# A change to a kernel

A Trainium2 kernel in raw Bass. Each change is traced through the code before it is run; then its result is given, and at the end why.

## The inputs

From the reference program:

~~~python
kernel_name = 'mk_gps_d1_gnn_r8_2c2934'
~~~

The reference program's inputs, by name, type and shape:

~~~text
x: float32 [1250, 1024]
src: int32 [40000]
dst: int32 [40000]
edge_type_8: int32 [40000]
L0_gnn_weight: float32 [8, 1024, 1024]
L0_gnn_root: float32 [1024, 1024]
L0_gnn_bias: float32 [1024]
L0_gnn_w_gate: float32 [2048, 1024]
L0_gnn_b_gate: float32 [1024]
L0_mix_Wq: float32 [1024, 1024]
L0_mix_Wk: float32 [1024, 1024]
L0_mix_Wv: float32 [1024, 1024]
L0_mix_Wg: float32 [1024, 1024]
L0_mix_bg: float32 [1024]
L0_mix_Wo: float32 [1024, 1024]
L0_ffn_W_f: float32 [1024, 2048]
L0_ffn_b_f: float32 [1024]
L0_ffn_W_i: float32 [1024, 2048]
L0_ffn_b_i: float32 [1024]
L0_ffn_W_o: float32 [1024, 2048]
L0_ffn_b_o: float32 [1024]
L0_ffn_W_c: float32 [1024, 2048]
L0_ffn_b_c: float32 [1024]
~~~

## The kernel

This version passes the check below. Parts that the changes do not touch are left out, as marked.

~~~python
from contextlib import ExitStack
import concourse.bass as bass
from concourse import mybir
F32 = mybir.dt.float32
F32R = mybir.dt.float32r
BF16 = mybir.dt.bfloat16
I16 = mybir.dt.int16
I32 = mybir.dt.int32
ALU = mybir.AluOpType
ACT = mybir.ActivationFunctionType
AX = mybir.AxisListType
N = 1250
D = 1024
E = 40000
R = 8
T = 10
K = D // 128
H = 512
HEAD = 64
PAIRS = D // (2 * HEAD)
GRAN = 4
# ... lines 22 to 29 left out
COLS_OF = [40, 23, 21, 19, 18, 17, 16, 15, 14, 12]
# ... lines 31 to 34 left out
HALF_R = R // 2
# ... lines 36 to 39 left out
U_SEMS, TH_SEMS = 6, 2
# ... lines 41 to 49 left out
Y_, R_, V_, K_, X_, G_, Q_, O_, C_, I_, T_, F_, AL_, BE_, GA_, DE_ = range(16)
SEVEN = list(range(HALF_R))
# ... lines 52 to 59 stand in the diff
                                 (G_, 0), (G_, 1), (Q_, 0), (Q_, 1), (O_, 0), (O_, 1), (C_, 0), (C_, 1))]
STAGE += [(k, 0, h) for h in range(2) for k in (I_, T_, F_)]
STAGES = len(STAGE)
# ... lines 63 to 65 left out
def stage_of(kind, h, r=0):
# ... lines 67 to 69 left out
UNIT = [(s, 5 * p + m) for m in range(3) for p in range(2) for s in range(2)]
UNIT += [(s, 5 * p + m) for s in range(2) for p in range(2) for m in (3, 4)]
UNIT += [(s, i) for s in range(2, STAGES) for i in range(units_of(s))]
UNITS = len(UNIT)
POS = {u: q for q, u in enumerate(UNIT)}
LAST = [max(POS[s, i] for i in range(units_of(s))) for s in range(STAGES)]
FIRST = [min(POS[s, i] for i in range(units_of(s))) for s in range(STAGES)]
KIND = [STAGE[s][0] for s, _ in UNIT]
BLOCK_UNITS = LAST[BLOCK_STAGES - 1] + 1
def half_of(q):
    return divmod(UNIT[q][1], 5)
def follows(q):
    return KIND[q] == GA_ or (KIND[q] in (AL_, BE_) and half_of(q)[0] == 1)
def seeded_unit(q):
    return KIND[q] == BE_ and half_of(q)[0] == 0
# ... lines 85 to 91 stand in the diff
for _q in range(UNITS):
    if KIND[_q] not in BLOCKED:
# ... lines 94 to 101 left out
SEEDS_TO = [sum(KIND[p] in BLOCKED and seeded_unit(p) for p in range(q + 1)) for q in range(BLOCK_UNITS)]
SEEDS = SEEDS_TO[-1]
OUT_RING = 4
def unit_of(kind, r, p, m):
    return POS[STAGE.index((kind, r, 0)), 5 * p + m]
def relation_of(q):
    r = STAGE[UNIT[q][0]][1]
# ... lines 109 to 122 stand in the diff
    n = MADE_AT[q]
    return 16 * sum(counted(p) for p in MADE[n % OUT_RING:n + 1:OUT_RING])
# ... lines 125 to 145 stand in the diff
    for (_g, _n), _o in zip(SUM_ORDER.get(STAGE[_s][0], ()), SUM_BESIDE.get(STAGE[_s][0], ())):
        SUMS_AT.setdefault(FIRST[_s - 1] + _o, []).append((_s, _g, _n))
def sums_to(s, g, n):
# ... lines 149 to 191 stand in the diff
    return min(128, N - t * 128)
def in_res(q):
    kind, _, h = STAGE[UNIT[q][0]]
    return kind in IN_RES or (kind == C_ and h == 1)
STORED = (Y_, R_, V_, X_, G_, O_, F_, C_)
def stores_to(q):
    return sum(in_res(p) and KIND[p] in STORED for p in range(q % 3, q + 1, 3))
def side(t):
    first = t // 5 * HALF_N + SIDE_FROM[t % 5]
    return slice(first, first + SIDES[t % 5])
# ... lines 202 to 208 stand in the diff
    n = COLS + 2 * T * h
    return K * SUMS_FROM[h] + (j - COLS * h) * (K * (SUMS_TO[h] - SUMS_FROM[h])) // n
# ... lines 211 to 229 left out
        self.sem, self.n = sem, 0
# ... lines 231 to 235 left out
def build(nc, x, src, dst, edge_type, weight, root, bias, w_gate, b_gate, Wq, Wk, Wv, Wg, bg, Wo,
          W_iT, b_i, W_oT, b_o, W_cT, b_c, out):
    with ExitStack() as ctx:
        def sem(name):
            return ctx.enter_context(nc.semaphore(name))
        def dram(name, shape, dt=F32):
            return nc.dram_tensor(name, shape, dt).ap()
        xn_d = dram("xn_d", [N, D])
        o_d = dram("o_d", [N, D])
# ... lines 245 to 251 stand in the diff
        v_d = dram("v_d", [N, D])
        zx_d = dram("zx_d", [N, D])
        g_d = dram("g_d", [N, D])
# ... lines 255 to 268 left out
        def at(offset, name, shape, dt=F32):
# ... lines 270 to 289 left out
        aThi = put("aThi", [128, K, N], F32R)
        aTlo = put("aTlo", [128, K, N], F32R)
        aTraw = at(top[0] - up(4 * K * N), "aTraw", [128, K, N])
        aThraw = at(top[0] - 2 * up(4 * K * N), "aThraw", [128, K, N])
        Whi = put("Whi", [128, 2, K, H], F32R)
        Wlo = put("Wlo", [128, 2, K, H], F32R)
        Wraw = at(top[0] - 8 * K * H, "Wraw", [128, 2, K, H])
        Whraw = at(top[0] - 16 * K * H, "Whraw", [128, 2, K, H])
# ... lines 298 to 364 left out
        A = at(M + 18432, "A", [128, T, H])
# ... lines 366 to 371 left out
        acc = ctx.enter_context(nc.psum_tensor("acc", [128, 5, H], F32))
# ... lines 373 to 375 left out
        def turned_rows(w):
            return tp[:, :, :].rearrange("p h (b n) -> p (h b) n", n=128)[:, :, 0:w]
        w_raw = [sem(f"w_raw{i}") for i in range(2 * GRAN)]
        w_hi, w_lo, prod = sem("w_hi"), sem("w_lo"), sem("prod")
        evac_a, evac_v = sem("evac_a"), sem("evac_v")
# ... lines 381 to 384 left out
        xn_st = [sem(f"xn_st{i}") for i in range(XS)]
# ... lines 386 to 392 stand in the diff
        key_made, key_st, keys_in, ranked, held_made, tabled = (
# ... lines 394 to 420 left out
        kept_st = o_in + c_in
# ... lines 422 to 431 stand in the diff
        right_made = cell = sem("right_made_cell")
        a_hi = u_hi = sem("a_hi_u_hi")
# ... lines 434 to 443 stand in the diff
                 C_: w_gate[0:D, :], I_: W_iT, T_: W_cT, F_: W_oT}[kind]
            return a[:, half(h)]
        bias_of = {R_: bias, X_: b_gate, G_: bg, I_: b_i, T_: b_c, F_: b_o}
        def granule(a, n):
            s, g = divmod(n, GRAN)
            return a[:, s % 2, 2 * g:2 * g + 2, :]
        def load_beside(q):
            s, i = UNIT[q]
            if s < BLOCK_STAGES:
                return LOAD_AT.get(q, ())
            n = GRAN * (s + 1) + q - FIRST[s]
            return range(n, n + 1) if s + 1 < STAGES and q - FIRST[s] < GRAN else range(0)
        def split_beside(q):
            s, i = UNIT[q]
            if s < BLOCK_STAGES:
# ... lines 459 to 464 stand in the diff
        def made_in(q):
            return made[0:SIDES[half_of(q)[1]], MADE_AT[q] % OUT_RING, :]
        def bank(q):
            return acc[0:SIDES[half_of(q)[1]], BANK[q], :]
# ... lines 469 to 549 left out
        def _(sp):
            def load_w(n):
                s, g = divmod(n, GRAN)
                if s >= 2:
                    sp.wait_ge(prod, free_at(s - 2, g))
                kind, r, _ = STAGE[s]
                def fetch(a, of):
                    sp.dma_start(granule(a, n), of.rearrange("(b p) n -> p b n", p=128)).then_inc(w_raw[n % (2 * GRAN)], 16)
# ... lines 558 to 600 stand in the diff
                wait_made_stored(sp, of)
# ... lines 602 to 608 stand in the diff
            def load_x(t):
                sp.dma_start(xr[0:SIDES[t % 5], t % XS, :], x[side(t), :]).then_inc(x_in[t % XS], 16)
            def load_quarters(to, of, t, done):
                for a in range(4):
                    part = to[32 * a:32 * a + 32, :].rearrange("p (m f) -> p m f", f=QUARTER)
                    cols = slice(a * QUARTER, (a + 1) * QUARTER)
                    if t < T - 1:
                        sp.dma_start(part, blocks(of[rows(t), cols])).then_inc(done, 16)
                    else:
                        sp.dma_start(part[:, 0:3, :], blocks(of[t * 128:t * 128 + 96, cols])).then_inc(done, 16)
# ... lines 619 to 705 left out
            def store_o(g, last):
                sp.wait_ge(gated, reads_to(12 + 4 * g + (3 if last else 1)))
                cols = slice(3 * QUARTER, D) if last else slice(0, 3 * QUARTER)
                sp.dma_start(o_d[g * 384:g * 384 + 384, cols].rearrange("(t p) n -> p t n", p=128),
                             og[:, 3 * g:3 * g + 3, cols]).then_inc(rows_st, 16)
                if g == 2:
                    sp.dma_start(o_d[rows(T - 1), cols], og[0:width(T - 1), T - 1, cols]).then_inc(rows_st, 16)
# ... lines 713 to 719 stand in the diff
            def load_xs(h, t):
                n = T * h + t
                if n >= 2:
                    wait_evicted(sp, place(O_, (n - 2) // T, (n - 2) % T))
                else:
                    wait_evicted(sp, LAST[stage_of(G_, 1)])
                sp.dma_start(bias_sb[0:width(t), t % 2, :], xs_d[rows(t), half(h)]).then_inc(xs_in[t % 2], 16)
            def store_th(t):
                sp.wait_ge(th_made, t + 1)
                done = th_st[t % TH_SEMS]
                for a in range(4):
                    part = tx[32 * a:32 * a + 32, t % 2, :].rearrange("p (m f) -> p m f", f=QUARTER)
                    cols = slice(a * QUARTER, (a + 1) * QUARTER)
# ... lines 733 to 739 left out
            def load_c(n):
# ... lines 741 to 748 left out
                wait_stored(sp, place(O_, h, t))
# ... lines 750 to 754 left out
            def store_x1n(t):
                sp.wait_ge(ln2_done, 2 * (t + 1))
# ... lines 757 to 763 stand in the diff
                    sp.wait_ge(x1_turned, t - 1)
# ... lines 765 to 820 left out
            def x_rows(t):
                sp.wait_ge(ln_done, with_halves(t))
                sp.dma_start(xn_d[side(t), :], xnb[0:SIDES[t % 5], t % XS, :]).then_inc(xn_st[t % XS], 16)
                sp.wait_ge(xs_made, t + 1)
                sp.dma_start(xs_d[side(t), :], xr[0:SIDES[t % 5], t % XS, :]).then_inc(xs_st[t % XS], 16)
            def next_x(t):
                sp.wait_ge(xs_st[t % XS], 16 * (t // XS + 1))
# ... lines 828 to 833 stand in the diff
                    next_x(LN_AT[q] - 2)
# ... lines 835 to 848 stand in the diff
                    if q + 2 < BLOCK_UNITS and loads_part(q + 2) and not seeded_unit(q + 2):
# ... lines 850 to 860 left out
                    if q == edge_at(41, 0)[0]:
# ... lines 862 to 870 stand in the diff
                        load_g(0, 0)
# ... lines 872 to 889 left out
                    for h2 in range(2):
                        for t in range(T):
                            if q == place(C_, h2, t) - 1:
# ... lines 893 to 900 stand in the diff
                        store_x1(UNIT[q - 1][1])
                if x1_turn(q + 1) is not None:
                    load_x1n(x1_turn(q + 1))
# ... lines 904 to 913 stand in the diff
            for i in range(XS):
# ... lines 915 to 919 left out
        def _(pe):
# ... lines 921 to 971 left out
            def beside(q, k):
                s, i = UNIT[q]
# ... lines 974 to 980 stand in the diff
                if q and k == 5 and KIND[q - 1] == Q_:
# ... lines 982 to 998 left out
            for q in range(UNITS):
# ... lines 1000 to 1030 left out
                for k in range(K):
# ... lines 1032 to 1051 left out
                    elif q != FINAL:
                        to = acc[0:width(i), q % 3, :]
# ... lines 1054 to 1059 left out
                for e, c in enumerate(FINAL_PARTS):
# ... lines 1061 to 1065 left out
                    mm.then_inc(prod, 1)
        @block.scalar
        def _(act):
            def hi_w(n):
# ... lines 1070 to 1079 stand in the diff
                    act.wait_ge(prod, free_at(s - 2, g))
                nc.scalar.copy(granule(Whi, n), granule(Wraw, n)).then_inc(w_hi, 1)
            def keep_x(t):
# ... lines 1083 to 1105 stand in the diff
                if BEFORE[q] is not None:
                    wait_evicted(act, BEFORE[q])
                wait_part(act, q)
                nc.scalar.mul(bank(q), made_in(q), -1.0).then_inc(seeded, 1)
            def evict_made(q):
                wait_made_free(act, q)
                act.wait_ge(prod, q + 1)
                nc.scalar.copy(made_in(q), bank(q)).then_inc(evac_a, 1)
# ... lines 1114 to 1143 left out
            def load_tx(t):
# ... lines 1145 to 1148 left out
                for a in range(4):
                    part = tx[32 * a:32 * a + 32, t % 2, :].rearrange("p (m f) -> p m f", f=QUARTER)
                    cols, done = slice(a * QUARTER, (a + 1) * QUARTER), tx_in[t % 2]
# ... lines 1152 to 1165 left out
            def normalize_x1(t):
                act.wait_ge(ln2_ready, t + 1)
# ... lines 1168 to 1174 stand in the diff
                for to, of in ((lnb[0:w, t % 2, :], res[0:w, place(C_, 1, t) % 3, :]), (A[0:w, t, :], A[0:w, t, :])):
                    nc.scalar.activation(to, of, ACT.Identity, bias=scale[:, 3:4], scale=scale[:, 1:2]
                                         ).then_inc(ln2_done, 1)
            def gate_function(q):
                s, i = UNIT[q]
                kind, _, h = STAGE[s]
# ... lines 1181 to 1221 left out
            for q in range(UNITS + 1):
                if q == place(Q_, 0, 0):
                    general_sums()
                for k in range(K):
                    if q and k == 0 and by_act(q - 1):
                        if q > BLOCK_UNITS:
                            evict(q - 1)
                        elif seeded_unit(q - 1):
# ... lines 1230 to 1238 stand in the diff
                    if q and k == 1 and KIND[q - 1] in (G_, I_, T_, F_):
# ... lines 1240 to 1245 left out
                    if q == UNITS:
# ... lines 1247 to 1257 stand in the diff
                    if k == 6 and q in TURN_AT and TURN_AT[q] < 5:
# ... lines 1259 to 1277 left out
        def _(dve):
# ... lines 1279 to 1281 left out
                step.wait(dve)
# ... lines 1283 to 1290 stand in the diff
                dve.wait_ge(x_hi, with_halves(t))
# ... lines 1292 to 1330 stand in the diff
                nc.vector.tensor_tensor(kept(q), kept(q), bank(q), ALU.add).then_inc(evac_v, 1)
            def lo_turned(t, hi, count, done):
                dve.wait_ge(hi, count)
                nc.vector.tensor_tensor(aTlo[:, :, rows(t)], aTraw[:, :, rows(t)], aThi[:, :, rows(t)].bitcast(F32),
                                        ALU.subtract).then_inc(done, 1)
            def turn_quarters(of, t, done):
                of = of.rearrange("p (m j f) -> p j m f", m=4, f=32)
                if t < T - 1:
                    nc.vector.transpose(aTraw[:, :, rows(t)], of).then_inc(done, 1)
# ... lines 1340 to 1604 left out
            def elu_high(q):
# ... lines 1606 to 1615 left out
                nc.vector.scalar_tensor_tensor(a, p, 0.0, a, ALU.max, ALU.add).then_inc(evac_v, 1)
            def evict(q):
                s, i = UNIT[q]
                kind, _, h = STAGE[s]
# ... lines 1620 to 1622 left out
                    free_res(dve, q)
# ... lines 1624 to 1630 stand in the diff
                dve.wait_ge(bias_in, 16 * (n + 1))
                if kind == I_:
                    dve.wait_ge(x1_turned, i + 1)
                to = A[0:w, i, :] if kind == I_ else res[0:w, q % 3, :]
                nc.vector.tensor_tensor(to, p, bias_sb[0:w, n % 2, :], ALU.add).then_inc(evac_v, 1)
            def kv_to_sbuf(h):
                dve.wait_ge(kv_done, T * (h + 1))
                both, n = misc[:, 0:260].rearrange("p (m n) -> p m n", n=65), slice(4 * h, 4 * h + 4)
                for e in range(2):
                    own = slice(e * HEAD, (e + 1) * HEAD)
# ... lines 1641 to 1726 left out
            for q in range(UNITS + 1):
                for k in range(K):
                    if k == 0 and q in TURN_O_AT:
                        turn_o(TURN_O_AT[q])
                    if q and k == 0:
# ... lines 1732 to 1734 left out
                        elif kind == BE_ and not by_act(q - 1):
# ... lines 1736 to 1741 stand in the diff
                            make_x1(q - 1)
# ... lines 1743 to 1756 left out
                    if k == 0 and q in LN_AT:
# ... lines 1758 to 1768 stand in the diff
                    for t in range(T):
                        if (q, k) == edge_at(23 + t // 2, 2 + 4 * (t % 2)):
# ... lines 1771 to 1783 left out
                    for h in range(2):
# ... lines 1785 to 1791 left out
                        if (q, k) == edge_at(58 + 15 * h, 2):
# ... lines 1793 to 1801 stand in the diff
                    if q == place(V_, 0, 5) and k == 0:
# ... lines 1803 to 1832 left out
        def _(pool):
# ... lines 1834 to 1837 left out
            def rows_sum(t):
                pool.wait_ge(ln_done, with_halves(t))
                a = xr[0:SIDES[t % 5], t % XS, :]
                nc.gpsimd.tensor_tensor(a, a, xnb[0:SIDES[t % 5], t % XS, :], ALU.add).then_inc(xs_made, 1)
            def add_quarters(s, g, n):
# ... lines 1843 to 1857 stand in the diff
            def edge_codes():
# ... lines 1859 to 1868 left out
            def read_run(i, t):
                pool.indirect_dma_start(
                    runs[:, t, i * RUN:(i + 1) * RUN], None, code_d,
                    bass.IndirectOffsetOnAxis(ap=run_row[:, i, t:t + 1], axis=0),
                    bounds_check=RUN_ROWS - 1, oob_is_err=False).then_inc(runs_in, 16)
            def send_rows(h, t):
                pool.indirect_dma_start(
                    slot_d[h], bass.IndirectOffsetOnAxis(ap=slot[:, h, t:t + 1], axis=0),
                    table[:, h, t, :], None).then_inc(sent[h], 16)
# ... lines 1878 to 1952 left out
                rows_sum(t)
# ... lines 1954 to 1974 stand in the diff
            nc.gpsimd.memset(ring[:, :, :], 0.0).then_inc(zeroed, 1)
# ... lines 1976 to 2013 left out
def kernel(**inputs):
# ... lines 2015 to 2024 left out
    for name in names:
# ... lines 2026 to 2032 left out
        args.append(nc.dram_tensor(f"in_{name}", a.shape, mybir.dt.from_np(a.dtype), kind="ExternalInput").ap())
    args.append(nc.dram_tensor("out_x", [N, D], F32, kind="ExternalOutput").ap())
# ... lines 2035 to 2037 left out
~~~

## The check

Each version is built for the chip and then run in the instruction-level simulator with its race detector on. The run must end, and the outputs must be finite and agree with the reference within bounds. A version can fail by a data race, a semaphore race, a deadlock, NaN or inf, wrong values, a read of memory that it has not written, or a refusal by the build. The simulator fills memory that was never written with NaN and refuses most reads of bytes that still belong to an earlier tile.

## Change 1, to the kernel above

~~~diff
--- before.py
+++ after.py
@@ -52,8 +52,8 @@
 SIDES = (128, 128, 126, 126, 117)
 SIDE_FROM = [sum(SIDES[:m]) for m in range(5)]
 HALF_N = N // 2
-STAGE = [(AL_, r, 0) for r in SEVEN] + [(DE_, r, 0) for r in SEVEN[::2]]
-STAGE += [(k, r, 0) for r in SEVEN for k in (BE_, GA_)]
+STAGE = [(AL_, r, 0) for r in SEVEN] + [(k, r, 0) for r in SEVEN for k in (BE_, GA_)]
+STAGE += [(DE_, r, 0) for r in SEVEN[::2]]
 BLOCK_STAGES = len(STAGE)
 STAGE += [(Y_, r, h) for r in range(HALF_R, R) for h in range(2)]
 STAGE += [(k, 0, h) for k, h in ((R_, 0), (R_, 1), (V_, 0), (K_, 0), (V_, 1), (K_, 1), (X_, 0), (X_, 1),
@@ -85,7 +85,9 @@
 def by_act(q):
     if KIND[q] in (BE_, GA_):
         return half_of(q)[0] == 0
-    return KIND[q] in (Y_, V_, AL_, DE_)
+    return KIND[q] in (Y_, V_, AL_)
+def act_reads(q):
+    return by_act(q) or KIND[q] == BE_
 BANK, BEFORE = [], []
 _holder = {}
 _next = 0
@@ -109,14 +111,14 @@
     return r + half_of(q)[0] if KIND[q] == DE_ else r
 def made_by(q):
     r, (p, m) = relation_of(q), half_of(q)
-    return unit_of(DE_, r - r % 2, r % 2, m) if p else unit_of(AL_, r, 0, m)
+    return unit_of(BE_, r, 1, m) if KIND[q] == DE_ else unit_of(AL_, r, 0, m)
 def quadrant(q):
     p = half_of(q)[0]
     return {AL_: (0, 1 - p), DE_: (1, 0), BE_: (1, 0), GA_: (1 - p, 1)}[KIND[q]]
 MADE = [q for q in range(BLOCK_UNITS) if KIND[q] != GA_ or half_of(q)[0] == 0]
 MADE_AT = {q: n for n, q in enumerate(MADE)}
 def loads_part(q):
-    return KIND[q] == BE_
+    return seeded_unit(q) or KIND[q] == DE_
 def stores_made(q):
     return not seeded_unit(q)
 def count_to(counted, q):
@@ -125,21 +127,17 @@
 MADE_STORED = [16 * sum(stores_made(p) for p in MADE[i::OUT_RING]) for i in range(OUT_RING)]
 MADE_LOADED = [16 * sum(loads_part(p) for p in MADE[i::OUT_RING]) for i in range(OUT_RING)]
 KEPT_STORED = 16 * len(SEVEN)
-LEFT_AT = {AL_: (0, 1), DE_: (3, 3), BE_: (2, 0), GA_: (1, 3)}
-AL_LAST, DE_FIRST, BE_FIRST = HALF_R - 1, HALF_R, STAGE.index((BE_, 0, 0))
-BE_LAST, GA_LAST = BLOCK_STAGES - 2, BLOCK_STAGES - 1
-SWAP = [(0, 0, POS[AL_LAST, 4], FIRST[DE_FIRST] + 1, (FIRST[DE_FIRST] + 5, FIRST[DE_FIRST] + 6)),
-        (1, 1, LAST[AL_LAST], FIRST[DE_FIRST] + 5, (FIRST[DE_FIRST] + 9, FIRST[DE_FIRST] + 10)),
-        (2, 3, LAST[BE_FIRST - 1], FIRST[BE_FIRST] + 1, (FIRST[BE_FIRST] + 5, FIRST[BE_FIRST] + 6)),
-        (None, 2, POS[BE_LAST, 4], FIRST[BE_LAST] + 6, (FIRST[GA_LAST], FIRST[GA_LAST] + 1)),
-        (None, 0, LAST[BE_LAST], FIRST[GA_LAST] + 1, (FIRST[GA_LAST] + 5, FIRST[GA_LAST] + 6)),
-        (None, 1, POS[GA_LAST, 4], FIRST[GA_LAST] + 6, (FIRST[GA_LAST] + 8, FIRST[GA_LAST] + 9)),
-        (None, 3, LAST[GA_LAST], BLOCK_UNITS, (BLOCK_UNITS + 1, BLOCK_UNITS + 1))]
-LEFT_FOR = {FIRST[DE_FIRST]: 1, FIRST[BE_FIRST]: 2, POS[BE_FIRST, 5]: 4, FIRST[BE_FIRST + 1]: 6,
-            POS[BE_FIRST + 1, 5]: 8, BLOCK_UNITS: 14, BLOCK_UNITS + 4: 16}
-SUM_ORDER = {DE_: [(0, 1), (1, 1), (0, 2), (1, 2), (2, 1), (3, 1), (0, 3), (1, 3), (2, 2), (3, 2), (2, 3), (3, 3)],
-             BE_: [(0, 1), (1, 1), (0, 2), (1, 2)], GA_: [(0, 1), (1, 1)]}
-SUM_BESIDE = {DE_: (-2, -2, 0, 0, 2, 2, 3, 3, 5, 5, 8, 8), BE_: (2, 2, 3, 4), GA_: (-1, 0)}
+LEFT_AT = {AL_: (0, 1), BE_: (3, 0), GA_: (2, 1), DE_: (3, 3)}
+AL_LAST, BE_FIRST, DE_FIRST = HALF_R - 1, HALF_R, STAGE.index((DE_, 0, 0))
+BE_LAST, GA_LAST = DE_FIRST - 2, DE_FIRST - 1
+SPREAD = [(3, 0, POS[AL_LAST, 4], 35), (3, 3, 0, 37), (2, 1, LAST[AL_LAST], 41), (2, 2, 0, 43)]
+SWAP = [(3, POS[BE_LAST, 4], FIRST[BE_LAST] + 6, FIRST[GA_LAST] + 1),
+        (0, LAST[BE_LAST], FIRST[GA_LAST] + 1, FIRST[GA_LAST] + 6),
+        (2, POS[GA_LAST, 4], FIRST[GA_LAST] + 6, FIRST[DE_FIRST] + 2),
+        (1, LAST[GA_LAST], FIRST[DE_FIRST] + 1, FIRST[DE_FIRST] + 7)]
+LEFT_FOR = {FIRST[BE_FIRST]: 2, FIRST[BE_FIRST + 1]: 4, FIRST[DE_FIRST]: 6, BLOCK_UNITS: 12}
+SUM_ORDER = {BE_: [(0, 1), (1, 1), (0, 2), (1, 2), (0, 3), (1, 3)], GA_: [(0, 1), (1, 1)]}
+SUM_BESIDE = {BE_: (2, 2, 3, 4, 5, 6), GA_: (-1, 0)}
 SUMS_BEFORE = [sum(len(SUM_ORDER.get(STAGE[p][0], ())) for p in range(s)) for s in range(STAGES)]
 SUMS_AT = {}
 for _s in range(BLOCK_STAGES):
@@ -149,43 +147,43 @@
     return SUMS_BEFORE[s] + SUM_ORDER[STAGE[s][0]].index((g, n)) + 1
 def raw_loads(n):
     s, g = divmod(n, GRAN)
-    return {DE_: 4, BE_: 2 - g // 2, GA_: 2 - g // 2}.get(STAGE[s][0], 1)
+    return {BE_: 2, GA_: 2 - g // 2}.get(STAGE[s][0], 1)
 def raw_to(n, loads):
     return 16 * (loads + sum(raw_loads(p) for p in range(n % (2 * GRAN), n, 2 * GRAN)))
 def free_at(s, g):
     if s < BLOCK_STAGES:
         return max(POS[s, 5 * (g // 2) + m] for m in range(5)) + 1
     return LAST[s] + 1
-LOAD_AT = {LAST[0] + 1: list(range(2 * GRAN, 3 * GRAN))}
+LOAD_AT = {POS[0, 4] + 1: [2 * GRAN, 2 * GRAN + 1], LAST[0] + 1: [2 * GRAN + 2, 2 * GRAN + 3]}
 for _g in range(GRAN):
     LOAD_AT.setdefault(FIRST[2] + _g, []).append(3 * GRAN + _g)
 for _s in range(4, BLOCK_STAGES + 1):
     for _g, _o in enumerate((-5, -4, 0, 1)):
         LOAD_AT.setdefault(FIRST[_s - 1] + _o, []).append(GRAN * _s + _g)
-MORE_AT = {}
+FOUR_AT = {}
 for _s in range(BLOCK_STAGES):
-    if STAGE[_s][0] == DE_:
-        for _g, _n, _o in ((0, 1, 0), (1, 1, 0), (0, 2, 3), (1, 2, 3), (2, 1, 5), (3, 1, 5), (2, 2, 8), (3, 2, 9)):
-            MORE_AT.setdefault(FIRST[_s - 1] + _o, []).append((GRAN * _s + _g, _n))
+    if STAGE[_s][0] == BE_:
+        FOUR_AT[FIRST[_s - 1] + 7], FOUR_AT[FIRST[_s - 1] + 8] = (_s, 0), (_s, 1)
 SPLIT_AT = {}
 for _s in range(1, BLOCK_STAGES):
-    _at = {AL_: (3, 5, 6, 8), DE_: (7, 8, 12, 13), BE_: (5, 6, 7, 8), GA_: (2, 3, 5, 6), Y_: (2, 3, 5, 6)}[STAGE[_s + 1][0]]
+    _at = {AL_: (3, 5, 6, 8), BE_: (7, 8, 11, 12), GA_: (4, 5, 6, 7), DE_: (3, 4, 6, 7), Y_: (3, 4, 6, 7)}[STAGE[_s + 1][0]]
     for _g, _o in enumerate((LAST[0] + 2, LAST[0] + 3, FIRST[2], FIRST[2] + 1) if _s == 1 else _at):
         SPLIT_AT.setdefault(_o if _s == 1 else FIRST[_s] + _o, []).append(GRAN * (_s + 1) + _g)
 SPLIT_ORDER = [0, 1, 4, 5, 2, 3, 6, 7] + list(range(8, GRAN * STAGES))
 SPLIT_RANK = {n: j for j, n in enumerate(SPLIT_ORDER)}
 FINAL = UNITS - 1
 FINAL_PARTS = (slice(0, H // 2), slice(H // 2, H))
-BY_ACT_TO = [sum(by_act(p) for p in range(q + 1)) for q in range(UNITS)]
-BY_DVE_TO = [sum(1 + (KIND[p] == BE_) for p in range(q + 1) if not by_act(p)) for q in range(UNITS)]
+BY_ACT_TO = [sum(act_reads(p) for p in range(q + 1)) for q in range(UNITS)]
+BY_DVE_TO = [sum(not by_act(p) for p in range(q + 1)) for q in range(UNITS)]
 QUARTER = D // 4
 TAIL = N - 32
 LN_AT = {3: 2, 4: 3, 7: 4, 12: 5, 14: 6, 16: 7, 18: 8, 20: 9}
 TURN_AT = {2: 1, 6: 2, 10: 3, 11: 4, 14: 5, 16: 6, 18: 7, 20: 8, 22: 9}
-RIGHT_AT = (24, 26, 28, 30, 34)
-RIGHT_SPLIT_AT = {34: 3, 36: 2}
+RIGHT_AT = (26, 28, 30, 32)
+KEPT_STORE_AT = {13: 0, 23: 2, 25: 3, 26: 1}
+READS_AT = 29
 def edge_at(q, k):
-    return divmod(280 + (8 * (q - 17) + k) * 13 // 8, 8)
+    return divmod(240 + (8 * (q - 17) + k) * 13 // 8, 8)
 def place(kind, h, i, r=0):
     return POS[stage_of(kind, h, r), i]
 def width(t):
@@ -202,7 +200,7 @@
 def left(z):
     return slice(4 * (z % 2), 4 * (z % 2) + 4), slice(z // 2 * HALF_N, (z // 2 + 1) * HALF_N)
 BIASED = [s for s in range(STAGES) if STAGE[s][0] in (R_, X_, G_, I_, T_, F_)]
-SUMS_FROM = (place(Y_, 0, 2, HALF_R), place(R_, 0, 3))
+SUMS_FROM = (place(Y_, 0, 4, HALF_R), place(R_, 0, 3))
 SUMS_TO = (place(R_, 0, 3), place(G_, 1, 7))
 def step_tick(j):
     h = STEPS[j][0]
@@ -245,7 +243,7 @@
         x1n_d = dram("x1n_d", [N, D])
         xs_d = dram("xs_d", [N, D])
         ax_d = dram("ax_d", [128, K, N])
-        as_d = dram("as_d", [3, 128, K // 2, HALF_N])
+        t4_d = [dram(f"t4_d{r}", [H, H]) for r in SEVEN]
         y_d = [dram(f"y_d{h}", [HALF_R * N, D]) for h in range(2)]
         ur_d = dram("ur_d", [N, D])
         ua_d = dram("ua_d", [N, D])
@@ -386,7 +384,7 @@
         xs_st = [sem(f"xs_st{i}") for i in range(XS)]
         ln_var, ln_root, ln_done, xs_made, x_turned, x_hi, x_lo = (
             sem(n) for n in ("ln_var", "ln_root", "ln_done", "xs_made", "x_turned", "x_hi", "x_lo"))
-        x1n_st = [sem(f"x1n_st{i}") for i in range(2)]
+        t4_st = x1n_st = [sem(f"t4_st_x1n_st{i}") for i in range(2)]
         edges_in, edges_made, tail_made, codes_st, samples_in = (
             sem(n) for n in ("edges_in", "edges_made", "tail_made", "codes_st", "samples_in"))
         place_const, run_made, runs_in = sem("place_const"), sem("run_made"), sem("runs_in")
@@ -422,10 +420,11 @@
         made_st = g_in = [sem(f"made_st_g_in{i}") for i in range(OUT_RING)] + [sem(f"part_in_g_in{i}") for i in range(2)]
         v_in = [sem(f"part_in_v_in{i}") for i in range(2)]
         part_in = g_in[4:6] + v_in
-        xs_in = [sem(f"xs_in{i}") for i in range(2)]
-        ax_st = tx_in = [sem(f"ax_st_tx_in{i}") for i in range(2)]
+        xs_in = [sem(f"ax_st_xs_in{i}") for i in range(2)]
+        tx_in = [sem(f"ax_st_tx_in{i}") for i in range(2)]
+        ax_st = xs_in + tx_in
         a_in = z_in = [sem(f"a_in_z_in{i}") for i in range(2)]
-        as_st = rows_st = sem("as_st_rows_st")
+        rows_st = sem("rows_st")
         w_sum = p_made = sem("w_sum_p_made")
         seeded = ln2_root = sem("seeded_ln2_root")
         x_kept = cell_th = sem("x_kept_cell_th")
@@ -434,10 +433,10 @@
         a_lo = u_lo = sem("a_lo_u_lo")
         G_FROM, V_FROM = MADE_STORED + MADE_LOADED[0:2], MADE_LOADED[2:4]
         O_FROM, C_FROM = [KEPT_STORED] * 2, [KEPT_STORED] * 3
-        TX_FROM, ROWS_FROM = 32, 48
+        XS_FROM, TX_FROM, X1N_FROM = 16, 16, KEPT_STORED
         Z_FROM = [16 * len(range(i, len(SWAP), 2)) for i in range(2)]
-        P_FROM, LN2_FROM, CELL_TH_FROM, CELL_FROM = SUMS_BEFORE[BLOCK_STAGES], SEEDS, 2 * T, 5
-        TURNED_FROM = 2 + 2 * len(SWAP)
+        P_FROM, LN2_FROM, CELL_TH_FROM, CELL_FROM = SUMS_BEFORE[BLOCK_STAGES], SEEDS, 2 * T, 4
+        TURNED_FROM = len(SPREAD) + 2 * len(SWAP)
         def source_of(s):
             kind, r, h = STAGE[s]
             a = {Y_: weight[r], R_: root, V_: Wv, K_: Wk, X_: w_gate[D:2 * D, :], G_: Wg, Q_: Wq, O_: Wo,
@@ -459,6 +458,9 @@
                 return SPLIT_AT.get(q, ())
             n = GRAN * (s + 1) + i // 2 - 1
             return range(n, n + 1) if s + 1 < STAGES and i in (2, 4, 6, 8) else range(0)
+        def kept_left(z):
+            (k0, n), (k1, _) = left(2), left(3)
+            return (aThraw[:, k1, n], aThraw[:, k0, n], aTraw[:, k0, n], aTraw[:, k1, n])[z]
         def kept(q):
             m = half_of(q)[1]
             return res[0:SIDES[m], m, :] if m < 3 else bias_sb[0:SIDES[m], m - 3, :]
@@ -558,43 +560,35 @@
                 if kind == AL_:
                     fetch(Wraw, quarter(r, g // 2, 0, g % 2))
                 elif kind == DE_:
-                    fetch(Wraw, quarter(r + g // 2, 0, 0, g % 2))
-                    fetch(Whraw, quarter(r + g // 2, 0, 1, g % 2))
+                    sp.wait_ge(t4_st[g % 2], 16 * (r + g // 2 + 1))
+                    fetch(Wraw, t4_d[r + g // 2][g % 2 * 256:g % 2 * 256 + 256, :])
                 elif kind in (BE_, GA_) and g < 2:
                     fetch(Whraw, quarter(r, 0, 1, g))
                     fetch(Wraw, quarter(r, 0, 0, g))
                 elif kind in (BE_, GA_):
                     fetch(Wraw, quarter(r, 1, 1, g - 2))
+                    if kind == BE_:
+                        fetch(Whraw, quarter(r, 1, 0, g - 2))
                 else:
                     fetch(Wraw, source_of(s)[g * 256:(g + 1) * 256, :])
             def quarter(r, up_down, side_half, p):
                 first = up_down * H + p * 256
                 return weight[r][first:first + 256, half(side_half)]
-            def load_more(n, summed):
-                s, g = divmod(n, GRAN)
-                sp.wait_ge(w_sum, sums_to(s, g, summed))
-                sp.dma_start(granule(Whraw, n), quarter(STAGE[s][1] + g // 2, 1, summed - 1, g % 2)
-                             .rearrange("(b p) n -> p b n", p=128)).then_inc(w_raw[n % (2 * GRAN)], 16)
+            def store_four(s, p):
+                r = STAGE[s][1]
+                sp.wait_ge(w_sum, sums_to(s, p, 3))
+                sp.dma_start(t4_d[r][p * 256:p * 256 + 256, :].rearrange("(b p) n -> p b n", p=128),
+                             granule(Whraw, GRAN * s + 2 + p)).then_inc(t4_st[p], 16)
             def store_left(z):
                 k, n = left(z)
                 sp.wait_ge(x_kept, 2 * (5 if z < 2 else T))
-                a = (aTraw, aThraw, aThraw, aTraw)[z]
-                _, right = left(2)
-                sp.dma_start(ax_d[:, k, n], a[:, k, right]).then_inc(ax_st[z // 2], 16)
-            def store_combined(j):
-                sp.wait_ge(right_made, (1, 2, 4)[j])
-                k, right = left((2, 2, 3)[j])
-                sp.dma_start(as_d[j], (aTraw, aThraw, aThraw)[j][:, k, right]).then_inc(as_st, 16)
+                sp.dma_start(ax_d[:, k, n], kept_left(z)).then_inc(ax_st[z], 16)
             def load_left(n):
-                of, z, after, _, _ = SWAP[n]
+                z, after, _, _ = SWAP[n]
                 sp.wait_ge(prod, after + 1)
                 k, cols = left(z)
-                if of is None:
-                    sp.wait_ge(ax_st[z // 2], 32)
-                    sp.dma_start(aTraw[:, k, cols], ax_d[:, k, cols]).then_inc(a_in[n % 2], 16)
-                else:
-                    sp.wait_ge(as_st, 48)
-                    sp.dma_start(aTraw[:, k, cols], as_d[of]).then_inc(a_in[n % 2], 16)
+                sp.wait_ge(ax_st[z], 16)
+                sp.dma_start(aTraw[:, k, cols], ax_d[:, k, cols]).then_inc(a_in[n % 2], 16)
             def load_part(q):
                 wait_made_free(sp, q)
                 of = made_by(q)
@@ -602,7 +596,7 @@
                 sp.dma_start(made_in(q), block_rows(of)).then_inc(part_in[MADE_AT[q] % OUT_RING], 16)
             def store_summed(q):
                 wait_evicted(sp, q)
-                if KIND[q] == BE_:
+                if KIND[q] == DE_:
                     sp.dma_start(block_rows(q), made_in(q)).then_inc(made_st[MADE_AT[q] % OUT_RING], 16)
                 else:
                     sp.dma_start(block_rows(q), kept(q)).then_inc(kept_st[half_of(q)[1]], 16)
@@ -713,7 +707,7 @@
             def load_o(t):
                 g = min(t // 3, 2)
                 if t == 3 * g:
-                    sp.wait_ge(rows_st, ROWS_FROM + 16 * (8 if g == 2 else 2 * g + 2))
+                    sp.wait_ge(rows_st, 16 * (8 if g == 2 else 2 * g + 2))
                 if t >= 2:
                     sp.wait_ge(o_in[t % 2], O_FROM[t % 2] + quarters_in(t - 2, 2))
                 load_quarters(og[:, t, :], o_d, t, o_in[t % 2])
@@ -757,7 +751,7 @@
                 sp.dma_start(x1n_d[rows(t), half(0)], A[0:width(t), t, :]).then_inc(x1n_st[t % 2], 16)
                 sp.dma_start(x1n_d[rows(t), half(1)], lnb[0:width(t), t % 2, :]).then_inc(x1n_st[t % 2], 16)
             def load_x1n(t):
-                sp.wait_ge(x1n_st[t % 2], 32 * (t // 2 + 1))
+                sp.wait_ge(x1n_st[t % 2], X1N_FROM + 32 * (t // 2 + 1))
                 if t < 2:
                     wait_th_stored(sp, 8 + t)
                 else:
@@ -828,6 +822,9 @@
                 load_x(t + XS)
             x_rows(0)
             for q in range(UNITS + 1):
+                if q < BLOCK_UNITS:
+                    for n in load_beside(q):
+                        load_w(n)
                 if q in TURN_AT:
                     x_rows(TURN_AT[q])
                 if q in LN_AT and 2 <= LN_AT[q] < T - XS + 2:
@@ -835,14 +832,10 @@
                 if q < UNITS:
                     s, i = UNIT[q]
                     kind, _, h = STAGE[s]
-                    for z in range(4):
-                        if q == (13, 13, 23, 23)[z]:
-                            store_left(z)
-                    for j in range(3):
-                        if q == RIGHT_AT[(0, 1, 3)[j]] + 1:
-                            store_combined(j)
+                    if q in KEPT_STORE_AT:
+                        store_left(KEPT_STORE_AT[q])
                     for n in range(len(SWAP)):
-                        if q == SWAP[n][3]:
+                        if q == SWAP[n][2]:
                             load_left(n)
                     if q + 4 < BLOCK_UNITS and seeded_unit(q + 4):
                         load_part(q + 4)
@@ -862,9 +855,8 @@
                         store_keys()
                     if q == edge_at(42, 0)[0]:
                         load_keys()
-                    if q == edge_at(61, 0)[0]:
+                    if q == BLOCK_UNITS + 1:
                         load_edges(0)
-                    if q == edge_at(76, 0)[0]:
                         load_edges(1)
                     if q == place(Q_, 0, 0):
                         general_sums()
@@ -893,8 +885,10 @@
                                 load_c(T * h2 + t)
                             if q == place(F_, h2, t) - 1:
                                 load_f(T * h2 + t)
-                if q and q - 1 < BLOCK_UNITS and not by_act(q - 1):
+                if q and q - 1 < BLOCK_UNITS and not by_act(q - 1) and KIND[q - 1] != BE_:
                     store_summed(q - 1)
+                if q in FOUR_AT:
+                    store_four(*FOUR_AT[q])
                 if q:
                     store_unit(q - 1)
                     if KIND[q - 1] == C_ and STAGE[UNIT[q - 1][0]][2] == 0:
@@ -904,10 +898,9 @@
                 if x1_norm(q - 2) is not None:
                     store_x1n(x1_norm(q - 2))
                 if q < UNITS:
-                    for n in load_beside(q):
-                        load_w(n)
-                    for n, summed in MORE_AT.get(q, ()):
-                        load_more(n, summed)
+                    if q >= BLOCK_UNITS:
+                        for n in load_beside(q):
+                            load_w(n)
             for i in range(3):
                 sp.wait_ge(res_st[i], 16 * (max(stores_to(q) for q in range(i, UNITS, 3)) + (i == FINAL % 3)))
             sp.wait_ge(x1_st, 16 * T)
@@ -974,7 +967,7 @@
                 kind, _, h = STAGE[s]
                 if q in TURN_AT and k == 2:
                     turn_x(TURN_AT[q])
-                if q == edge_at(79, 2)[0] and k == 2:
+                if q == place(Y_, 0, 4, HALF_R) and k == 2:
                     any_bad()
                 if q and k == 6 and KIND[q - 1] == K_:
                     kv_tile(STAGE[UNIT[q - 1][0]][2], UNIT[q - 1][1])
@@ -1070,10 +1063,10 @@
                 s, g = divmod(n, GRAN)
                 kind = STAGE[s][0]
                 act.wait_ge(w_raw[n % (2 * GRAN)], raw_to(n, raw_loads(n)))
-                if kind == DE_:
-                    act.wait_ge(w_sum, sums_to(s, g, 3))
                 if kind == BE_:
-                    act.wait_ge(w_sum, sums_to(s, g, 2) if g < 2 else sums_to(s, g - 2, 1))
+                    act.wait_ge(w_sum, sums_to(s, g % 2, 2))
+                    if g >= 2:
+                        act.wait_ge(t4_st[g % 2], 16 * (STAGE[s][1] + 1))
                 if kind == GA_ and g < 2:
                     act.wait_ge(w_sum, sums_to(s, g, 1))
                 if s >= 2 and g % 2 == 0:
@@ -1083,23 +1076,29 @@
                 m = t % 5
                 if t < 5:
                     act.wait_ge(x_lo, with_halves(t))
-                for k, a in ((slice(0, 4), aThraw if t >= 5 else aTraw), (slice(4, 8), aTraw if t >= 5 else aThraw)):
-                    nc.scalar.copy(a[:, k, side(5 + m)], turned_rows(SIDES[m])[:, k, :]
-                                   ).then_inc(x_kept, 1)
+                for k in (0, 1):
+                    to = (aTraw[:, 4 * k:4 * k + 4, side(5 + m)] if t >= 5 else
+                          aThraw[:, 4 - 4 * k:8 - 4 * k, side(5 + m)])
+                    nc.scalar.copy(to, turned_rows(SIDES[m])[:, 4 * k:4 * k + 4, :]).then_inc(x_kept, 1)
             def hi_x(t):
                 act.wait_ge(x_turned, with_halves(t))
                 if t < 5:
                     nc.scalar.copy(aThi[:, :, side(t)], turned_rows(SIDES[t])).then_inc(x_hi, 1)
                 else:
                     keep_x(t)
-            def hi_right(z):
-                act.wait_ge(right_made, 5 if z == 2 else 4)
-                act.wait_ge(as_st, 48)
-                k, n = left(z)
-                nc.scalar.copy(aThi[:, k, n], aTraw[:, k, n]).then_inc(a_hi, 1)
+            def hi_spread(j):
+                of, to, after, _ = SPREAD[j]
+                act.wait_ge(right_made, 4)
+                if of == to:
+                    act.wait_ge(a_lo, j)
+                else:
+                    act.wait_ge(prod, after + 1)
+                (k, n), (own, cols) = left(of), left(to)
+                a = aTraw if of == to else aThraw
+                nc.scalar.copy(aThi[:, own, cols], a[:, k, n]).then_inc(a_hi, 1)
             def hi_left(n, c):
                 act.wait_ge(a_in[n % 2], 16 * (n // 2 + 1))
-                k, cols = left(SWAP[n][1])
+                k, cols = left(SWAP[n][0])
                 own = slice(k.start + 2 * c, k.start + 2 * c + 2)
                 nc.scalar.copy(aThi[:, own, cols], aTraw[:, own, cols]).then_inc(a_hi, 1)
             def seed(q):
@@ -1168,7 +1167,7 @@
                 if t == 0:
                     act.wait_ge(x1_st, 16 * T)
                 if t >= 2:
-                    act.wait_ge(x1n_st[t % 2], 32 * (t // 2))
+                    act.wait_ge(x1n_st[t % 2], X1N_FROM + 32 * (t // 2))
                 else:
                     act.wait_ge(u_turned, T)
                 w, scale = width(t), x1_scale[0:width(t), t % 2, :]
@@ -1230,9 +1229,11 @@
                             evict_kept(q - 1)
                         else:
                             evict_made(q - 1)
+                    if q and k == 0 and KIND[q - 1] == BE_ and not seeded_unit(q - 1):
+                        evict_made(q - 1)
                     if k == 1 and q + 1 < BLOCK_UNITS and seeded_unit(q + 1):
                         seed(q + 1)
-                    if q and k == 1 and q - 1 < BLOCK_UNITS and by_act(q - 1) and not seeded_unit(q - 1):
+                    if q and k == 1 and q - 1 < BLOCK_UNITS and act_reads(q - 1) and not seeded_unit(q - 1):
                         store_evicted(q - 1)
                     if q and k == 0 and KIND[q - 1] in (K_, Q_):
                         exponent(q - 1)
@@ -1247,11 +1248,12 @@
                         continue
                     if k == 1 and q in LN_AT:
                         root_x(LN_AT[q])
-                    if k == 5 and q in RIGHT_SPLIT_AT:
-                        hi_right(RIGHT_SPLIT_AT[q])
+                    for j in range(len(SPREAD)):
+                        if k == 5 and q == SPREAD[j][3]:
+                            hi_spread(j)
                     for n in range(len(SWAP)):
                         for c in range(2):
-                            if k == 5 and q == SWAP[n][4][c]:
+                            if k == 5 and q == SWAP[n][3] + c:
                                 hi_left(n, c)
                     if k == 3 and q in TURN_AT:
                         hi_x(TURN_AT[q])
@@ -1283,8 +1285,8 @@
             def lo_w(n):
                 s, g = divmod(n, GRAN)
                 dve.wait_ge(w_hi, SPLIT_RANK[n] + 1)
-                if STAGE[s][0] == BE_ and g >= 2:
-                    dve.wait_ge(w_sum, sums_to(s, g - 2, 2))
+                if STAGE[s][0] == BE_:
+                    dve.wait_ge(w_sum, sums_to(s, g % 2, 3))
                 nc.vector.tensor_tensor(granule(Wlo, n), granule(Wraw, n), granule(Whi, n).bitcast(F32),
                                         ALU.subtract).then_inc(w_lo, 1)
             def lo_x(t):
@@ -1292,39 +1294,39 @@
                 nc.vector.tensor_tensor(aTlo[:, :, side(t)], turned_rows(SIDES[t]), aThi[:, :, side(t)].bitcast(F32),
                                         ALU.subtract).then_inc(x_lo, 1)
             def make_right(j):
-                k0, k1 = slice(0, 4), slice(4, 8)
                 _, n = left(2)
-                to, a, b, way = ((aTraw[:, k0, n], aThraw[:, k0, n], aTraw[:, k0, n], ALU.subtract),
-                                 (aThraw[:, k0, n], aThraw[:, k0, n], aTraw[:, k1, n], ALU.subtract),
-                                 (aThraw[:, k1, n], aThraw[:, k1, n], aTraw[:, k1, n], ALU.subtract),
-                                 (aThraw[:, k1, n], aThraw[:, k1, n], aTraw[:, k0, n], ALU.add),
-                                 (aTraw[:, k0, n], aTraw[:, k1, n], aTraw[:, k0, n], ALU.subtract))[j]
+                up, low = slice(0, 4), slice(4, 8)
+                to, a, b, stored = ((aThraw[:, low, n], aTraw[:, up, n], aThraw[:, low, n], 0),
+                                    (aTraw[:, up, n], aTraw[:, up, n], aTraw[:, low, n], 2),
+                                    (aTraw[:, low, n], aTraw[:, low, n], aThraw[:, low, n], 3),
+                                    (aThraw[:, up, n], aThraw[:, up, n], aTraw[:, low, n], 1))[j]
                 dve.wait_ge(x_kept, 2 * T)
-                dve.wait_ge(ax_st[j % 2 if j < 2 else 0], 32)
-                if j == 4:
-                    dve.wait_ge(as_st, 48)
+                dve.wait_ge(ax_st[stored], 16)
                 if j:
                     dve.wait_ge(right_made, j)
-                nc.vector.tensor_tensor(to, a, b, way).then_inc(right_made, 1)
-            def lo_right(z):
-                dve.wait_ge(right_made, 5)
-                dve.wait_ge(ax_st[1], 32)
-                dve.wait_ge(a_hi, 4 - z)
-                k, n = left(z)
-                nc.vector.tensor_tensor(aTlo[:, k, n], aTraw[:, k, n], aThi[:, k, n].bitcast(F32), ALU.subtract
+                nc.vector.tensor_tensor(to, a, b, ALU.subtract).then_inc(right_made, 1)
+            def lo_spread(j):
+                of, to, _, _ = SPREAD[j]
+                dve.wait_ge(a_hi, j + 1)
+                dve.wait_ge(right_made, 4)
+                (k, n), (own, cols) = left(of), left(to)
+                a = aTraw if of == to else aThraw
+                nc.vector.tensor_tensor(aTlo[:, own, cols], a[:, k, n], aThi[:, own, cols].bitcast(F32), ALU.subtract
                                         ).then_inc(a_lo, 1)
             def lo_left(n, c):
-                dve.wait_ge(a_hi, 2 + 2 * n + c + 1)
-                k, cols = left(SWAP[n][1])
+                dve.wait_ge(a_hi, len(SPREAD) + 2 * n + c + 1)
+                k, cols = left(SWAP[n][0])
                 own = slice(k.start + 2 * c, k.start + 2 * c + 2)
                 nc.vector.tensor_tensor(aTlo[:, own, cols], aTraw[:, own, cols], aThi[:, own, cols].bitcast(F32),
                                         ALU.subtract).then_inc(a_lo, 1)
             def evict_middle(q):
-                dve.wait_ge(evac_a, BY_ACT_TO[POS[UNIT[q][0], UNIT[q][1] - 5]])
+                dve.wait_ge(evac_a, BY_ACT_TO[q])
                 dve.wait_ge(prod, q + 1)
                 nc.vector.tensor_tensor(kept(q), kept(q), bank(q), ALU.subtract).then_inc(evac_v, 1)
+            def evict_less(q):
                 wait_part(dve, q)
-                nc.vector.tensor_tensor(made_in(q), made_in(q), bank(q), ALU.subtract).then_inc(evac_v, 1)
+                dve.wait_ge(prod, q + 1)
+                nc.vector.tensor_tensor(made_in(q), bank(q), made_in(q), ALU.subtract).then_inc(evac_v, 1)
             def evict_last(q):
                 dve.wait_ge(evac_v, BY_DVE_TO[POS[UNIT[q][0] - 1, UNIT[q][1]]])
                 dve.wait_ge(prod, q + 1)
@@ -1624,7 +1626,7 @@
                 dve.wait_ge(prod, q + 1)
                 if kind == O_:
                     n = T * h + i
-                    dve.wait_ge(xs_in[i % 2], 16 * (T // 2 * h + i // 2 + 1))
+                    dve.wait_ge(xs_in[i % 2], XS_FROM + 16 * (T // 2 * h + i // 2 + 1))
                     nc.vector.tensor_tensor(res[0:w, q % 3, :], p, bias_sb[0:w, i % 2, :], ALU.add).then_inc(evac_v, 1)
                     return
                 n = BIASED.index(s)
@@ -1736,6 +1738,8 @@
                             evict_middle(q - 1)
                         elif kind == GA_ and not by_act(q - 1):
                             evict_last(q - 1)
+                        elif kind == DE_:
+                            evict_less(q - 1)
                         elif kind in (R_, X_, G_, O_, I_, T_, F_):
                             evict(q - 1)
                         if kind == C_:
@@ -1758,11 +1762,12 @@
                         ln_x(LN_AT[q])
                     if k == 4 and q in RIGHT_AT:
                         make_right(RIGHT_AT.index(q))
-                    if k == 6 and q in RIGHT_SPLIT_AT:
-                        lo_right(RIGHT_SPLIT_AT[q])
+                    for j in range(len(SPREAD)):
+                        if k == 6 and q == SPREAD[j][3]:
+                            lo_spread(j)
                     for n in range(len(SWAP)):
                         for c in range(2):
-                            if k == 6 and q == SWAP[n][4][c]:
+                            if k == 6 and q == SWAP[n][3] + c:
                                 lo_left(n, c)
                     if (q, k) == edge_at(17, 6):
                         edge_order()
@@ -1793,9 +1798,9 @@
                             tables(h)
                         if (q, k) == edge_at(59 + 15 * h, 1):
                             tables_weights(h)
-                    if (q, k) == edge_at(78, 5):
+                    if (q, k) == (place(Y_, 0, 2, HALF_R), 5):
                         columns_over()
-                    if (q, k) == edge_at(80, 2):
+                    if (q, k) == (place(Y_, 0, 5, HALF_R), 2):
                         which_path()
                     for j in STEP_AT.get(K * q + k, ()):
                         add_edges(j)
@@ -1843,15 +1848,13 @@
                 def add(to, of):
                     nc.gpsimd.tensor_tensor(to, to, of, ALU.add).then_inc(w_sum, 1)
                 kind, at = STAGE[s][0], GRAN * s + g
-                if kind == BE_ and n == 2:
-                    pool.wait_ge(w_sum, sums_to(s, g, 1))
-                    add(granule(Wraw, at), granule(Wraw, at + 2))
+                if kind == BE_ and n > 1:
+                    pool.wait_ge(w_sum, sums_to(s, g, n - 1))
+                    add(granule(Wraw, at) if n == 2 else granule(Whraw, at + 2), granule(Wraw, at + 2 if n == 2 else at))
                     return
-                pool.wait_ge(w_raw[at % (2 * GRAN)], raw_to(at, n + 1))
-                if n > 1:
-                    pool.wait_ge(w_sum, sums_to(s, g, n - 1))
+                pool.wait_ge(w_raw[at % (2 * GRAN)], raw_to(at, 2))
                 if kind == BE_:
-                    pool.wait_ge(w_raw[(at + 2) % (2 * GRAN)], raw_to(at + 2, 1))
+                    pool.wait_ge(w_raw[(at + 2) % (2 * GRAN)], raw_to(at + 2, 2))
                     add(granule(Wraw, at + 2), granule(Whraw, at))
                 else:
                     add(granule(Wraw, at), granule(Whraw, at))
@@ -1954,21 +1957,23 @@
             for q in range(BLOCK_UNITS):
                 for s, g, n in SUMS_AT.get(q, ()):
                     add_quarters(s, g, n)
-                if q == edge_at(28, 2)[0]:
+                reads = q - edge_at(READS_AT, 0)[0]
+                if reads == 0:
                     pool.wait_ge(codes_st, 48)
                     for i in range(XS):
                         pool.wait_ge(xn_st[i], 16 * x_tiles(i))
                         pool.wait_ge(xs_st[i], 16 * x_tiles(i))
                     pool.wait_ge(run_made, 3)
+                if 0 <= reads < T:
                     for i in range(2):
-                        for t in range(T):
-                            read_run(i, t)
+                        read_run(i, reads)
                 for h in range(2):
-                    if q == edge_at(59 + 15 * h, 1)[0]:
+                    sends = q - edge_at(59 + 15 * h, 4)[0]
+                    if sends == 0:
                         pool.wait_ge(ranked, h + 1)
                         pool.wait_ge(tabled, h + 1)
-                        for t in range(T):
-                            send_rows(h, t)
+                    if 0 <= sends < T:
+                        send_rows(h, sends)
             for h in range(2):
                 pool.wait_ge(sent[h], 16 * T)
             pool.wait_ge(held_made, 1)
~~~

### Trace

1. The diff in order.
- STAGE: order becomes AL×4, then BE,GA pairs ×4, then DE×2 (14 block stages, 140 units).
- `by_act` drops DE_; `act_reads` adds all BE_ units. `made_by`, `loads_part`, the LEFT_AT/SPREAD/SWAP/LEFT_FOR/SUM tables and `raw_loads` change.
- LOAD_AT, FOUR_AT, SPLIT_AT, RIGHT_AT, KEPT_STORE_AT, edge_at and SUMS_FROM change.
- DRAM: `as_d` goes and `t4_d` arrives. Semaphores: `t4_st` aliases `x1n_st`; `ax_st = xs_in + tx_in`; `as_st` is gone; offsets XS_FROM, TX_FROM, X1N_FROM.
- sp: load_w order, store_four, store_left, load_left. act: hi_w, keep_x, hi_spread, evict_made for BE. dve: make_right, lo_spread, evict_less. pool: the third sum, with reads and sends spread out.

2. Algebra of the new scheme. AL uses quadrant (0,1-p), BE (1,0), GA (1-p,1), DE (3,3 in LEFT_AT). keep_x for t<5 handles k=0 into aThraw[4:8] and k=1 into aThraw[0:4]; for t≥5 it writes aTraw[0:4] and aTraw[4:8]. The column slice is `side(5+m)` in both cases, the right half. Call the first-half rows X00 (k low), X01 (k high), the second-half X10, X11. Then aThraw low = X00, aThraw up = X01, aTraw up = X10, aTraw low = X11.

3. make_right, with up = 0:4 and low = 4:8 as named in code. aThraw[low]=X00, aThraw[up]=X01, aTraw[up]=X10, aTraw[low]=X11. Step 0: aThraw[low] = X10−X00 (S3-like). Step 1: aTraw[up] = X10−X11. Step 2: aTraw[low] = X11−(X10−X00) = X00+X11−X10. Step 3: aThraw[up] = X01−(X00+X11−X10) = X01−X00−X11+X10. Is each stored original written out before it is overwritten? `stored` 0,2,3,1 select kept_left: z=0 → aThraw[:,k1], z=1 → aThraw[:,k0], z=2 → aTraw[:,k0], z=3 → aTraw[:,k1]. left(2) gives k=0:4, left(3) gives 4:8. So each overwritten buffer matches its store: step 0 aThraw low is z 0, step 1 aTraw up is z 2, step 2 aTraw low is z 3, step 3 aThraw up is z 1. Each z has its own semaphore, 16. The chained `right_made ≥ j` orders the DVE read-after-write. Closed.

4. SPREAD: entries (of, to). j=0: of 3 to 0, aThraw[low]=X10−X00 into z0. j=1: of 3 to 3, aTraw[low]=X00+X11−X10. j=2: of 2 to 1, aThraw[up]. j=3: of 2 to 2, aTraw[up]=X10−X11. LEFT_AT gives BE (3,0): p=0 uses z3, p=1 uses z0; GA (2,1): p=0 uses z2, p=1 z1; DE (3,3). Winograd's form has seven products, with sums S1=X10+X11, S2=S1−X00, S3=X00−X10, S4=X01−S2. The signs here correspond to a variant in which X10's sign is flipped: −S2 would become X00+X11−X10, and S3 X10−X00, which agree.

5. Are the aThi/aTlo writes guarded against matmul reads? j=0 at q=35 writes z0 (k 0:4, first half) and waits prod ≥ POS[AL_LAST,4]+1. AL_LAST=3, so POS is 34, as stage 3 starts at 30 (UNIT's first twenty positions interleave stages 0 and 1). AL p=0 uses z0. Good. j=2 into z1 waits LAST[3]=39. j=1 into z3 and j=3 into z2 take the `of == to` path without a prod wait: does any earlier matmul read right-half aThi? AL p=0 uses z0 and p=1 z1, both first half. None reads z3 before j=1, or z2 before j=3. The branch waits `a_lo ≥ j`: j=1 waits for lo_spread(0), j=3 for lo_spread(2). Why is it needed? aThi's right half may alias the raw buffers: `aThraw = at(top[0] - 2*up(...))` and aTraw are placed from `top[0]` after both puts, so aThraw lies on aThi and aTraw on aTlo. Then z3 of aThi is the aThraw[low,right] storage and z2 is aThraw[up,right].

6. With this alias: j=0 reads aThraw[low] (aThi z3) and writes aThi z0; lo_spread(0) reads aThraw[low] again. j=1 then overwrites aThi z3 with a copy of aTraw[low], after `a_lo ≥ 1`. lo_spread(1) writes aTlo z3 in place from aTraw[low]: same bytes, elementwise, equal addresses. j=2 reads aThraw[up] into z1, j=3 overwrites aThi z2 after `a_lo ≥ 3`. All four close. Does lo_spread's write to aTlo z0 follow the matmuls? It waits a_hi ≥ j+1, whose hi_spread waited on prod. Good.

7. SWAP reloads with `aTraw[:, k, cols]`, which is aTlo storage: each waits prod > after. n=0, z3 after POS[BE_LAST,4]: BE p=0 of the last BE. n=1, z0 after LAST[BE_LAST]. n=2, z2 after GA p=0; n=3, z1 after LAST[GA_LAST]. DE needs X10,X11 or X00..: `quadrant(DE)=(1,0)` with LEFT_AT (3,3), LEFT_FOR[FIRST[DE]]=6. a_lo arithmetic: TURNED_FROM=4+2·4=12. LEFT_FOR for DE is 6, i.e. four spread plus n=0's two halves. BLOCK_UNITS needs 12. DE p=0 and p=1 both on z3 (original X11 after reload), which is the row of quadrant 1: the fourth multiplicand T4·X11. But SWAP n=0 reloads z3 at FIRST[BE_LAST]+6 while BE p=1 reads z0. No conflict. hi n=0 at FIRST[GA_LAST]+1: no GA use of z3. hi n=1 at GA+6 on z0. hi n=2 at DE+2. Good.

8. ax_st counters: ax_st[z] is xs_in[0..1] then tx_in[0..1], each receiving one 16. XS_FROM=16 and TX_FROM=16 agree. Z_FROM for a_in: len(range(i,4,2))·16=32 each, agreeing with four loads. CELL_FROM=4 right_made. The earlier ROWS_FROM drop agrees with as_st's removal. X1N_FROM=KEPT_STORED=16·4=64: t4_st[p] receives one 16 per relation, 4 total, 64. The t4 semaphore waits are 16(r+1); stores for successive r on one semaphore could overlap: is store r finished before r+1 issues? hi_w of BE r with g≥2 waits t4_st ≥16(r+1), and reuse of the granule follows it. Does sp's store_four(r+1) causally follow? It waits w_sum for sums of stage r+1, whose loads into the same slot wait `prod` of stage s−2's use, after hi_w(r). Ordered.

9. Weight sums. BE loads g<2: Whraw=quarter(r,0,1,g)=W01, Wraw=W00; g≥2: Wraw=W11, Whraw=W10. Sum 1: Wraw[at+2]=W11−? ALU.add: W11+W01. Sum 2: Wraw[at] += Wraw[at+2]: W00+W01+W11. Sum 3: Whraw[at+2] += Wraw[at]: W10+W00+W01+W11 =T4. Whraw lies on Whi (placed from top after both puts) by the same layout. hi_w(BE g≥2) waits t4_st, so T4 is stored before Whi is overwritten. hi_w(g<2) waits sum 2, overwriting Whraw[at]=Whi, which sum 1 has consumed. lo_w for g<2 writes Wlo over Wraw in place: sum 3 reads Wraw[at], and lo_w waits sum 3. Good. Is the load of Whraw[at+2] covered before sum 3? Sum 1 waited w_raw[at+2] ≥ raw_to(at+2,2), on Pool, in chain. Good.

10. Timing on in-order queues. SUM_BESIDE for BE places sums at FIRST[s-1]+2,2,3,4,5,6; FOUR_AT at +7,+8; hi splits at +7,+8,+11,+12, i.e. BE loads g at FIRST[s-1]+(−5,−4,0,1). For s=4: granules 16,17 at 25,26, 18,19 at 30,31. FIRST[3]=30. load_w(18) waits prod free_at(2,2)=max POS[2,5..9]+1=30. Loads now precede other sp work at q=30: store work is behind. For s=4, g=0: free_at(2,0)=25 at q=25. Can prod reach 25 without later sp work? At q=25, load_w needs unit 24 to finish; store_left and x_rows for earlier q already issued, store_summed(q−1=24) is for DVE units only, none in AL. Closed. BE units at q: load_w at FIRST[s-1]-5 needs prod to stage s−2's p=0; for GA s=5: at 35.. needs free_at(3,0)=35; fine.

11. A deadlock question in DE: load_w for DE g waits t4_st ≥16(r+g//2+1), up to 64, with r=0: relations 0,1; r=2: relations 2,3. All four stores are issued during or before stage 9, well before the DE loads. DE stage 12 loads at FIRST[11]−5. Good. Does DE's source follow for r (2,0)? t4_d[r+g//2] is used with K halves: p=0 of DE uses relation r, p=1 r+1, as relation_of states. free_at by g//2 agrees.

12. Made parts. made_by(DE)=unit_of(BE_, r, 1, m), r the relation; BE p=1 is no longer seeded, evicted by ACT evict_made and stored through store_evicted. BE p=0 seeds from AL p=0. evict_less computes bank − part. evict_middle for GA? The call `evict_middle(q-1)` stays on `kind == BE_ and not by_act`: kept −= bank, waiting evac_a ≥ BY_ACT_TO[q]. BY_ACT_TO now counts act_reads, including BE p=1 itself, so DVE waits until ACT's evict_made(q) has read the bank: no same-bank collision. For BE p=0, by_act: the kept write by evict_kept precedes. For GA after `evict_last` waits evac_v BY_DVE_TO[...] ; BE p=1 now counts 1, matching one increment; DE 1. Bank reuse through wait_evicted uses by_act→evac_a, else evac_v; DVE's eviction of BE follows ACT's, so evac_v suffices.

13. Ring counts: G_FROM uses MADE_STORED for made slots and MADE_LOADED for the part loads; MADE excludes GA p=1, and includes 40 AL + 40 BE + 20 GA p=0 + 20 DE = 120. `stores_made` counts everything not seeded. GA p=0 is evicted by ACT. Fine: the DE part load uses `wait_made_free(sp, q)` two ahead, and the `wait_made_stored(sp, of)` refers to of in BE. `store_evicted` on ACT, in ring. Same-slot completion is kept by the derived sums. MADE_LOADED: seeded units 20 and DE 20, spread by index mod 4; the omitted part_in wait is derived from count_to.

14. Edges. edge_at now starts at 240 (q=30): edge_at(41,0)=240+192·13/8=552, q=69; edge_at(74,4): 240+(456+4)·13/8=987, q=123. Sends run q=123..132, below 140. edge_at(59,4): 240+340·13/8=792, q=99..108. Tables at edge_at(74,1): 982, q=122. Reads: edge_at(29,0)=396, q=49..58. Pool blocks there on codes_st, xn_st and run_made, while the weight sums follow it; xn rows are stored by q=22. load_edges moves to BLOCK_UNITS+1=141, and needs sent; columns_over and which_path move to Y units 2 and 5, q=142 and 145, SUMS_FROM to Y unit 4 = 144. columns_over at (142,5) precedes the sums at 144; any_bad at (144,2) on PE precedes which_path at (145,2). DVE add_edges at 144,0 precedes which_path; whether add_edges depends on which_path lies in left-out lines. Previously SUMS_FROM was unit 2 with which_path at edge_at(80,2)=280+822=1102, q=137, before it.

15. That reversal is a question: old columns_over at edge_at(78,5): 280+493·13/8=1081, q=135, any_bad at q=136; old sums began at 142. Now which_path comes at 145 after the first steps at 144. SUMS_TO−SUMS_FROM is in units times K, and the path choice most likely guards later reads; which_path's consumers are not printed.

16. Forecast. The riskiest accesses, the in-place spread over aThraw and the T4 store before `hi_w`, are closed by `a_lo ≥ j` and the `t4_st` wait. Semaphore offsets agree. The remaining doubt is in unprinted lines, around the edge steps and ring waits. A pass is forecast.

Verdict before the run: it passes the check (chance of passing: 66 in 100).

### Result

The version failed with a semaphore race.

~~~text
SemaphoreRace: SP (I-482) increments semaphore 247:a_in_z_in0 from 16 to 32 and is not ordered after Activation (I-12836)'s wait for it >= 16, which can be met by SP (I-464) (incremented it to 16) and also by this update: on hardware the wait may pass after either.
~~~

## Trying a fix

The message names a_in[0]. With the new four-entry SWAP, SP I-464 is load_left(0), I-482 is load_left(2), and I-12836 is a wait for 16 in hi_left(0, c). FIRST[GA_LAST] is 110: ACT reaches those waits at units 111 and 112. load_left(2), at 116, waits for prod >= 115 and its own ax_st, neither of which follows ACT's wait or I-464's completion. The first PE wait that asks for these halves is likely LEFT_FOR's 6 at unit 120. So either load may satisfy the wait for 16. Loads 1 and 3 share a_in[1] alike: splits at 116 and 117, load at 121 after prod >= 120. A repair must order each later load behind the earlier increments on its semaphore. A wait in load_left does so for both pairs and keeps the schedule tables.

~~~diff
--- before.py
+++ after.py
@@ -589,4 +589,6 @@
                 k, cols = left(z)
                 sp.wait_ge(ax_st[z], 16)
+                if n >= 2:
+                    sp.wait_ge(a_in[n % 2], 16 * (n // 2))
                 sp.dma_start(aTraw[:, k, cols], ax_d[:, k, cols]).then_inc(a_in[n % 2], 16)
             def load_part(q):
~~~

SP now sees load 0 complete before it issues load 2, and load 1 before load 3, so an uncounted increment comes after all that ACT's wait counted. SP issued the awaited loads earlier, and their completion needs nothing later, so no deadlock is added. Counts stay at 32, matching Z_FROM. The remaining risk is a second race hidden by this one, in the moved edge steps or the ring waits, whose lines are partly left out. Chance of passing: 77 in 100.

The patched version passed the check.

The run confirms that the added wait removes the reported race and that no other fault shows; the patched version was not run on a chip. It cures the fault for loads 0 and 2 and gives up only their possible overlap. The cause is wrong in "Loads 1 and 3 share a_in[1] alike": `store_summed` of unit 119 already puts SP after `lo_left(1, c)`, which follows those splits. There the wait adds no needed order. The try's "must order each later load behind the earlier increments" is stricter than the rule: ordering a later load after ACT's waits would do as well.

## Why change 1 failed

An increment that a wait did not count, but that could meet it too, is safe only after that wait or after the increments it counted; the DMA page of the Trainium skill adds that two DMAs in flight on one semaphore can fill each other's count. Before the change, for entries 0 and 2, PE could not finish unit 59 without ACT's evictions of the units between, since there are only five banks, so ACT was past its waits for entry 0 before SP issued the load of entry 2. The lines that choose the banks and wait for evictions are left out, so that path is inferred. A chip would read stale bytes only if load 0 were still in flight about ten units later: improbable, but not forbidden.

The trace in hindsight. Step 8 went wrong: "Z_FROM for a_in: len(range(i,4,2))·16=32 each, agreeing with four loads." It checked the final total and took right totals for ordered increments. It asked the needed question for `t4_st`, but not for `a_in`. Step 7 checked that reload for buffer overwrites alone.

Two smaller statements are false without bearing on the race. In step 4, flipping X10 alone gives −S2 = X00+X10−X11, which does not agree with the code; flipping both X00 and X10 gives S2 = X00+X11−X10 and S3 = X10−X00, which do. In step 12, BE p=1 was never seeded, since `seeded_unit` asks for half 0 in both versions; what it loses is its loaded part.

In the old table, entry 0 was split at 45 and 46 and entry 2 waited for unit 59. That distance was filled with DE units that ACT evicted.

Step 15 left its suspicion about `which_path` on "most likely"; the patched version keeps those lines and passes.

To carry over. When a change retimes loads that share a semaphore, check for each later load that its issuer is ordered after the consumer's wait for the earlier one, or after the earlier load's completion; matching totals do not show it.
